# A change to a kernel

A Trainium2 kernel in raw Bass. Each change is traced through the code before it is run; then its result is given, and at the end why.

## The inputs

From the reference program:

~~~python
kernel_name = 'mk_hybrid_d1_jaxref_r8_17b80a'
~~~

The reference program's inputs, by name, type and shape:

~~~text
L0_attn_a_x: float32 [8, 256, 128]
L0_attn_a_norm_w: float32 [128]
L0_attn_a_norm_b: float32 [128]
L0_attn_a_W_in: float32 [512, 128]
L0_attn_a_conv_w: float32 [256, 4]
L0_attn_a_conv_b: float32 [256]
L0_attn_a_W_dt: float32 [256, 256]
L0_attn_a_b_dt: float32 [256]
L0_attn_a_W_B: float32 [16, 256]
L0_attn_a_W_C: float32 [16, 256]
L0_attn_a_D: float32 [256]
L0_attn_a_A_log: float32 [256, 16]
L0_attn_a_W_out: float32 [128, 256]
L0_attn_b_W_attn: float32 [128, 384]
L0_attn_b_b_attn: float32 [384]
L0_attn_b_W_proj: float32 [128, 128]
L0_attn_b_b_proj: float32 [128]
L0_ffn_Wr1: float32 [128, 32]
L0_ffn_br1: float32 [32]
L0_ffn_Wr2: float32 [32, 8]
L0_ffn_br2: float32 [8]
L0_ffn_Ws1: float32 [128, 512]
L0_ffn_bs1: float32 [512]
L0_ffn_Ws2: float32 [512, 128]
L0_ffn_bs2: float32 [128]
L0_ffn_We1: float32 [8, 128, 512]
L0_ffn_be1: float32 [8, 512]
L0_ffn_We2: float32 [8, 512, 128]
L0_ffn_be2: float32 [8, 128]
~~~

## The kernel

This version passes the check below. Parts that the changes do not touch are left out, as marked.

~~~python
from contextlib import ExitStack
import math
import concourse.bass as bass
from concourse import mybir
P = 128
F32 = mybir.dt.float32
BF16 = mybir.dt.bfloat16
U32 = mybir.dt.uint32
ALU = mybir.AluOpType
ACT = mybir.ActivationFunctionType
AX_X = mybir.AxisListType.X
def hybrid_block_kernel(nc, t, out):
    B, S, C = t["L0_attn_a_x"].shape
    T = B * S
    NT = T // P
    NCH, CT = 4, NT // 4
    CW = CT * P
    BPC = CW // S
    DI, NS = t["L0_attn_a_A_log"].shape
    KC = t["L0_attn_a_conv_w"].shape[1]
    NE, _, FI = t["L0_ffn_We1"].shape
    NI = FI // P
    RH = t["L0_ffn_Wr1"].shape[1]
    NH, HD = 16, C // 16
    NG, GH = 4, 4
    QT = S // P
    EPS = 1e-5
    assert C == P and DI == 2 * P and BPC == 2 and QT == 2 and NG * GH == NH
    with ExitStack() as ctx:
        def sb(name, shape, dt=F32):
            return ctx.enter_context(nc.sbuf_tensor(name, shape, dt))
        def sem(name):
            return ctx.enter_context(nc.semaphore(name))
        bank = [ctx.enter_context(nc.psum_tensor(f"bank{i}", [P, 512], F32)) for i in range(8)]
        X = sb("X", [P, NT, C])
        D = sb("D", [P, NT, C])
        U = sb("U", [P, NT, C])
# ... lines 38 to 40 left out
        ident = sb("ident", [P, P])
# ... lines 42 to 44 left out
        stage = sb("stage", [P, 2, CT, C])
        xnT = sb("xnT", [P, 2, CW])
# ... lines 47 to 49 left out
        st_r = sb("st_r", [P, NT])
# ... lines 51 to 81 left out
        NB, UB = -(-((2 * T + NE * (P - 1)) // P) // 4) * 4, 4
# ... lines 83 to 113 left out
        more = w_nat[:, 768:896].rearrange("p (e n) -> p e n", e=NE)
# ... lines 115 to 140 left out
        wat = sb("wat", [P, 3 * C])
        ra = arena[:, 8192:8320].rearrange("p (h i) -> p h i", h=2 * NH)
        rb = arena[:, 8320:8448].rearrange("p (h i) -> p h i", h=2 * NH)
        wqk = sb("wqk", [P, 2 * NH, 32])
        bat = arena[0:1, 9888:9888 + 2 * C]
        rope = arena[:, 10144:10400].rearrange("p (q h i) -> p q h i", q=2, h=2 * NH)
        bra = arena[0:1, 8448:8576].rearrange("p (h i) -> p h i", h=2 * NH)
        brb = arena[0:1, 8576:8704].rearrange("p (h i) -> p h i", h=2 * NH)
# ... lines 149 to 152 left out
        bqk = sb("bqk", [P, 2 * NG])
        bv = sb("bv", [P, C])
        bpj = sb("bpj", [P, C])
        wpj = sb("wpj", [P, C])
        qblk = arena[:, 0:8192].rearrange("p (s g j t) -> p s g j t", s=2, g=NG, j=GH)
        PR = arena[:, 8192:8192 + 3072].rearrange("p (s n) -> p s n", s=2)
        PT = arena[:, 11264:11264 + 3072].rearrange("p (s n) -> p s n", s=2)
        kT = arena[:, 14336:16384].rearrange("p (s g t) -> p s g t", s=2, g=NG)
        va = U[:].rearrange("p n c -> p (n c)").rearrange("p (s q h d) -> p s q h d", s=2, q=QT, h=NH)
        ngm = sb("ngm", [P, 2, QT, GH])
        conv_f = conv[:].rearrange("p s h t -> p (s h t)")
        oT = conv_f[:, 0:2 * S].rearrange("p (s t) -> p s t", s=2)
        rden = sb("rden", [P, 2, QT, GH])
        yat = conv_f[:, 2 * S:4 * S].rearrange("p (s q h d) -> p s q h d", s=2, q=QT, h=NH)
        yT = conv_f[:, 4 * S:6 * S].rearrange("p (s t) -> p s t", s=2)
        ld_x = sem("ld_x")
        ld_a = sem("ld_a")
        ld_f = sem("ld_f")
        ld_b = sem("ld_b")
        n_ld = {"x": 0, "a": 0, "f": 0, "b": 0}
        st_hole = sem("st_hole")
        st_zero = sem("st_zero")
        st_wbc = sem("st_wbc")
        st_tr = sem("st_tr")
        st_cp = sem("st_cp")
        st_const = sem("st_const")
        st_A = sem("st_A")
        st_rope = sem("st_rope")
# ... lines 181 to 187 stand in the diff
            return bass.ds(c * n, n)
        def bcast(ap, n):
            return ap.unsqueeze(ap.ndim).broadcast_to(list(ap.shape) + [n])
        act_steps = sem("act_steps")
        pool_steps = sem("pool_steps")
        def apart(engine, steps=act_steps):
            engine.sem_inc(steps, 1)
        LN = {k: {q: sem(f"{k}_{q}") for q in ("m", "c", "q", "v", "s", "r")} for k in ("ln0", "ln1", "lnf0", "lnb", "lnf1")}
        def ln_vector(v, k, src, dst):
            s = LN[k]
            nc.vector.tensor_reduce(st_sum[:], src, AX_X, ALU.add).then_inc(s["m"], 1)
            v.wait_ge(s["m"], 1)
            nc.vector.tensor_scalar(st_mean[:], st_sum[:], 1.0 / C, None, ALU.mult).then_inc(s["m"], 1)
            v.wait_ge(s["m"], 2)
            nc.vector.tensor_tensor(dst, src, bcast(st_mean[:], C), ALU.subtract).then_inc(s["c"], 1)
            v.wait_ge(s["q"], 1)
            nc.vector.tensor_reduce(st_sum[:], SQ[:].rearrange("p (n c) -> p n c", c=C), AX_X,
                                    ALU.add).then_inc(s["v"], 1)
            v.wait_ge(s["s"], 1)
            nc.vector.reciprocal(st_r[:], st_sd[:]).then_inc(s["r"], 1)
            v.wait_ge(s["r"], 1)
        def ln_scalar(a, k, src):
# ... lines 210 to 213 left out
            nc.scalar.activation(st_sd[:], st_sum[:], ACT.Sqrt, bias=eps_t[:, 0:1], scale=1.0 / C).then_inc(s["s"], 1)
        eps_t = sb("eps_t", [P, 1])
        one_t = sb("one_t", [P, 1])
        m1_st, m1_tr, m1_xn, m1_xz, m1_xe, m1_ze, m1_cd, m1_cv, m1_xc = (
            sem("m1_" + q) for q in ("st", "tr", "xn", "xz", "xe", "ze", "cd", "cv", "xc"))
        m2_mm, m2_ab, m2_ex, m2_re, m2_hi, m2_r, m2_md, m2_st, m2_ln = (
            sem("m2_" + q) for q in ("mm", "ab", "ex", "re", "hi", "r", "md", "st", "ln"))
        m3_dt, m3_dx, m3_a, m3_bb, m3_cb, m3_cs, m3_b, m3_sc, m3_hc, m3_ns, m3_ya, m3_y, m3_o, m3_x = (
            sem("m3_" + q) for q in ("dt", "dx", "a", "bb", "cb", "cs", "b", "sc", "hc", "ns", "ya", "y", "o", "x"))
        FS = {q: sem(f"f_{q}") for q in (
            "st", "tr", "xt", "r1", "r1s", "lg", "g", "ge", "ga", "mk", "pf", "ix", "eb", "py", "pd", "sc",
            "l1", "h", "l2", "x", "ld0", "ld1", "ld2", "ld3", "bt", "bx", "wc", "b1", "bh", "b2", "by", "bd", "so0", "so1", "so2", "so3", "dn")}
# ... lines 226 to 233 stand in the diff
                    step(i, j)
            for j in range(UB):
                step(NB // UB - 1, j)
        def exists(i, j):
            return j < UB or not isinstance(i, int)
        XB, RB = (0, 1, 6, 7), (2, 3, 4, 2)
        def ffn_scalar(a, k, ln):
            f = FS
            ln_scalar(a, ln, D)
            for c in range(NCH):
                a.wait_ge(f["tr"], c + 1 + k * RUN["tr"])
                nc.scalar.activation(xT[:, cols(c)], bank[XB[c]][:], ACT.Copy).then_inc(f["xt"], 1)
            a.wait_ge(f["st"], NCH + k * RUN["st"])
            for q in range(2):
                nc.scalar.activation(pay[:, q, :, 0:C], D[:], ACT.Copy).then_inc(f["py"], 1)
            a.wait_ge(f["ge"], 1 + k * RUN["ge"])
            nc.scalar.activation(gex[:], gex[:], ACT.Exp).then_inc(f["ga"], 1)
            a.wait_ge(f["ge"], 2 + k * RUN["ge"])
            nc.scalar.activation(wk[:, 1, :], wk[:, 0, :], ACT.Exp, scale=1.0 / 2).then_inc(f["ga"], 1)
            with a.Fori(0, NCH // 2) as i:
                for s in range(2):
                    c = 2 * i + s
                    a.wait_ge(f["l2"], c + 1 + k * RUN["l2"])
                    for b in range(NI):
                        a.wait_ge(f["l1"], c * NI + b + 1 + k * RUN["l1"])
                        nc.scalar.activation(hsT[s][:, b, :], bank[b][:], ACT.Silu,
                                             bias=b1s[:, b:b + 1]).then_inc(f["h"], 1)
            def x_out(i, j):
                a.wait_ge(f["bt"], i * UB + j + 1 + UB + k * RUN["bt"])
                nc.scalar.activation(xbT[:, j % UB, :], bank[j % 2][:, 0:P], ACT.Copy).then_inc(f["bx"], 1)
            def hidden(i, j):
                a.wait_ge(f["wc"], i * UB + j + 1 + k * RUN["wc"])
                a.wait_ge(f["b1"], i * UB + j + 1 + k * RUN["b1"])
                for b in range(NI):
                    last = nc.scalar.activation(hbT[:, j % UB, b, :], bank[2 + j % 2][:, b * P:(b + 1) * P], ACT.Silu,
                                                bias=wst[j % UB][:, FI + b:FI + b + 1])
                last.then_inc(f["bh"], 1)
            def step(i, j):
                if exists(i, j + 2):
                    x_out(i, j + 2)
                if exists(i, j + 1):
                    hidden(i, j + 1)
            x_out(0, 0)
            x_out(0, 1)
            hidden(0, 0)
            each_block(a, step)
        def ffn_pool(p, k):
# ... lines 281 to 289 left out
            for n in range(NT):
                for q in range(2):
                    nc.gpsimd.indirect_dma_start(slots[k], bass.IndirectOffsetOnAxis(ap=slot[:, q, n:n + 1], axis=0),
                                                 pay[:, q, n, :], None).then_inc(f["sc"], 16)
            with p.Fori(0, NB // UB) as i:
# ... lines 295 to 301 left out
        def ffn_sync(sp, k):
            f = FS
            sp.wait_ge(f["sc"], 16 * 2 * NT + k * RUN["sc"])
            with sp.Fori(0, NB // UB) as i:
                for u in range(UB):
                    n = i * UB + u
                    sp.wait_ge(f["bt"], n + 1 + k * RUN["bt"])
                    sp.wait_ge(f["bd"], n + 1 + k * RUN["bd"])
                    sp.dma_start(xrow[:, u, :], slots[k][bass.ds(n * P, P), :]).then_inc(f[f"ld{u}"], 16)
            for u in range(UB):
                sp.wait_ge(f[f"so{u}"], 16 * (NB // UB) + 16 + k * RUN["so"])
            yv = results.rearrange("(q n p) c -> p q n c", q=2, p=P)
            for c in range(NCH):
                for q in range(2):
                    sp.dma_start(yin[:, q, c * CT:(c + 1) * CT, :],
                                 yv[:, q, c * CT:(c + 1) * CT, :]).then_inc(f[f"ld{c}"], 16)
        def ffn_vector(v, k, ln):
            f = FS
            ln_vector(v, ln, X[:], D[:])
            for c in range(NCH):
                nc.vector.tensor_tensor(D[:, c * CT:(c + 1) * CT, :], D[:, c * CT:(c + 1) * CT, :],
                                        bcast(st_r[:, c * CT:(c + 1) * CT], C), ALU.mult).then_inc(f["st"], 1)
# ... lines 324 to 413 left out
            def step(i, j):
                if exists(i, j + 1):
                    where(i, j + 1)
                result(i, j)
                if exists(i, j + UB - 1):
                    weights(i, j + UB - 1)
# ... lines 420 to 427 left out
            for c in range(NCH):
                v.wait_ge(f[f"ld{c}"], (k + 1) * RUN["ld"])
                for q in range(2):
                    for n in range(c * CT, (c + 1) * CT):
                        if q:
                            v.wait_ge(f["dn"], n + c * CT + 1 + k * RUN["dn"])
                        nc.vector.scalar_tensor_tensor(out=X[:, n, :], in0=yin[:, q, n, :], scalar=wk[:, 3 - q, n:n + 1],
                                                       in1=X[:, n, :], op0=ALU.mult, op1=ALU.add).then_inc(f["dn"], 1)
            v.wait_ge(f["dn"], 2 * NT + k * RUN["dn"])
            assert g[0] == (k + 1) * RUN["g"]
        def ffn_tensor(pe, k):
            f = FS
            for c in range(NCH):
                pe.wait_ge(f["st"], c + 1 + k * RUN["st"])
                for n in range(CT):
                    last = nc.tensor.transpose(bank[XB[c]][:, n * P:(n + 1) * P], D[:, c * CT + n, :], ident[:])
                last.then_inc(f["tr"], 1)
# ... lines 445 to 469 left out
            def shared2(c):
                pe.wait_ge(f["h"], c * NI + NI + NI + k * RUN["h"])
                pe.wait_ge(f["x"], c + 1 + k * RUN["x"])
                for n in range(CT):
# ... lines 474 to 488 left out
            def turn(i, j):
                pe.wait_ge(f[f"ld{j % UB}"], 16 * (i + j // UB + 1) + k * RUN["ld"])
                pe.wait_ge(f["bx"], i * UB + j + 1 + k * RUN["bx"])
                nc.tensor.transpose(bank[j % 2][:, 0:P], xrow[:, j % UB, 0:C], ident[:]).then_inc(f["bt"], 1)
# ... lines 493 to 508 left out
                                            start=(b == 0), stop=(b == NI - 1))
                last.then_inc(f["b2"], 1)
            def step(i, j):
                if exists(i, j + 2):
                    turn(i, j + 2)
                if exists(i, j + 1):
                    layer1(i, j + 1)
                layer2(i, j)
            turn(0, 0)
# ... lines 518 to 530 stand in the diff
        def probsT(g, kt):
# ... lines 532 to 591 stand in the diff
                nc.vector.reciprocal(rden[:, g % 2, :, :], o[:, :, :, HD]).then_inc(f["rd"], 1)
# ... lines 593 to 664 stand in the diff
                        last = nc.tensor.matmul(bank[6][32 * j:32 * j + 32, kt * P:S], va[:, s, kt, GH * g + j, :],
                                                probsT(g, kt)[:, j, :], start=(kt == 0), stop=(kt == QT - 1),
                                                tile_position=(0, 32 * j), skip_group_check=True)
# ... lines 668 to 735 stand in the diff
            xv = t["L0_attn_a_x"].rearrange("b (q p) c -> p (b q) c", p=P)
            for c in range(NCH):
                sp.dma_start(X[:, c * CT:(c + 1) * CT, :], xv[:, c * CT:(c + 1) * CT, :]).then_inc(ld_x, 16)
            def load(key, s, dst, src, **how):
                sp.dma_start(dst, src, **how).then_inc(s, 16)
                n_ld[key] += 16
            def rows(v):
                return v.rearrange("(a n) -> a n", a=1)
            def column(dst, v, h=1):
                load("a", ld_a, dst, v.rearrange("(h p) -> p h", h=h), allow_slow_non_contiguous=True)
            load("a", ld_a, ident[:], t["c_ident"])
# ... lines 747 to 757 left out
            sp.wait_ge(st_wbc, 1)
# ... lines 759 to 761 left out
            load("b", ld_b, wat[:], t["L0_attn_b_W_attn"])
            load("b", ld_b, rope, t["c_rope"].partition_broadcast(P))
            load("b", ld_b, bat, rows(t["L0_attn_b_b_attn"])[:, 0:2 * C])
            load("b", ld_b, bv[:], t["L0_attn_b_b_attn"][2 * C:3 * C].partition_broadcast(P))
            load("b", ld_b, bpj[:], t["L0_attn_b_b_proj"].partition_broadcast(P))
            load("b", ld_b, wpj[:], t["L0_attn_b_W_proj"])
# ... lines 768 to 780 left out
            load("f", ld_f, br1[:], t["L0_ffn_br1"].rearrange("(p a) -> p a", a=1))
            load("f", ld_f, br2[:], t["L0_ffn_br2"].partition_broadcast(P))
            load("f", ld_f, iota[:], t["c_iota"].partition_broadcast(P))
            load("f", ld_f, iotaP[:], t["c_iotaP"].partition_broadcast(P))
            load("f", ld_f, fresh[:], t["c_fresh"].partition_broadcast(P))
            load("f", ld_f, dest[:], t["c_dest"])
            load("f", ld_f, tri[:], t["c_tri"])
            ffn_sync(sp, 0)
            ffn_sync(sp, 1)
# ... lines 790 to 797 stand in the diff
            pool.sem_inc(m3_hc, 4)
            nc.gpsimd.memset(hole[:, 0:C], 0.0).then_inc(st_hole, 1)
            nc.gpsimd.memset(hole[:, C:SW], float(4 * T)).then_inc(st_hole, 1)
            pool.wait_ge(st_hole, 2)
            half = NB // 2
            for u in range(UB):
                nc.gpsimd.dma_start(slots[u // 2].rearrange("(n p) w -> p n w", p=P)[:, u % 2 * half:(u % 2 + 1) * half, :],
                                    hole[:].unsqueeze(1).broadcast_to([P, half, SW])).then_inc(FS[f"so{u}"], 16)
            nc.gpsimd.memset(wbc_n, 0.0).then_inc(st_wbc, 1)
# ... lines 807 to 811 left out
            nc.gpsimd.memset(wqk[:], 0.0).then_inc(st_zero, 1)
# ... lines 813 to 816 left out
            nc.gpsimd.tensor_copy(identb[:], ident[:]).then_inc(st_const, 1)
            nc.gpsimd.tensor_copy(sel[:], sel_f).then_inc(st_const, 1)
            pool.wait_ge(ld_b, LOADED_B)
            nc.gpsimd.tensor_copy(cmask[:].rearrange("p (j k) -> p j k", k=P),
                                  cmask_f.unsqueeze(1).broadcast_to([P, 512 // P, P])).then_inc(st_const, 1)
            pool.wait_ge(ld_b, LOADED_B)
            n = 0
            for w, wa, wb, o in ((wat[:, 0:2 * C], ra, rb, wqk[:, :, 0:HD]),
                                 (bat, bra, brb, bqk_r[:, :, 0:HD])):
                p = w.shape[0]
                pair = w.rearrange("p (h i two) -> p h i two", h=2 * NH, two=2)
                turned = o.rearrange("p h (i two) -> p h i two", two=2)
                cos, sin = rope[0:p, 0, :, :], rope[0:p, 1, :, :]
                for first, second, op in ((0, 1, ALU.subtract), (1, 0, ALU.add)):
                    nc.gpsimd.tensor_tensor(wa, pair[:, :, :, first], cos, ALU.mult).then_inc(st_rope, 1)
                    nc.gpsimd.tensor_tensor(wb, pair[:, :, :, second], sin, ALU.mult).then_inc(st_rope, 1)
                    n += 2
                    pool.wait_ge(st_rope, n)
                    nc.gpsimd.tensor_tensor(turned[:, :, :, first], wa, wb, op).then_inc(st_rope, 1)
                    n += 1
                    pool.wait_ge(st_rope, n)
            with pool.Fori(0, NCH) as c:
                for n in range(NS):
                    pool.wait_ge(m3_cs, c * NS + n + 1 + 2)
                    for h in range(2):
                        k = 2 * n + h
                        pool.wait_ge(m3_sc, c * 2 * NS + k + 1 + NR)
                        nc.gpsimd.tensor_tensor(hst[:, k % NR, :], hst[:, k % NR, :], Csb[:, n % 2, :],
                                                ALU.mult).then_inc(m3_hc, 1)
            pool.wait_ge(m3_x, 2 * NCH)
            nc.gpsimd.memset(arena[:, 0:8192], 0.0).then_inc(st_qz, 1)
            nc.gpsimd.memset(va, 0.0).then_inc(st_qz, 1)
            pool.wait_ge(st_qz, 2)
            nc.gpsimd.memset(va[:, :, :, :, HD:HD + 1], 1.0).then_inc(st_qz, 1)
            ffn_pool(pool, 0)
            ffn_pool(pool, 1)
        @block.scalar
        def _(act):
            act.sem_inc(m1_xe, 4)
            act.sem_inc(m1_ze, 2)
            act.sem_inc(m1_xc, 4)
            act.sem_inc(m2_ab, 4)
            act.sem_inc(m2_hi, 2)
            act.sem_inc(m3_cs, 2)
# ... lines 861 to 867 stand in the diff
            ln_scalar(act, "ln1", D)
            act.wait_ge(ld_a, LOADED_A)
            with act.Fori(0, NCH // 2) as i:
                for s in range(2):
                    c = 2 * i + s
                    act.wait_ge(m1_tr, c + 1 + 2)
                    nc.scalar.activation(xnT[:, s, :], bank[6 + s][:], ACT.Identity, bias=nb[:, 0:1],
                                         scale=nw[:, 0:1]).then_inc(m1_xn, 1)
                    act.wait_ge(m1_cv, 2 * c + 2)
                    for h in range(2):
                        act.wait_ge(m1_xz, 4 * c + h + 1)
                        nc.scalar.activation(xpad[:, s, h, :, KC - 1:KC - 1 + S],
                                             bank[2 * s + h][:].rearrange("p (b t) -> p b t", b=BPC),
                                             ACT.Copy).then_inc(m1_xe, 1)
# ... lines 882 to 891 left out
            nc.scalar.activation(Am[:], Am[:], ACT.Exp).then_inc(st_A, 1)
            with act.Fori(0, NCH // 2) as i:
                for s in range(2):
                    c = 2 * i + s
                    for h in range(2):
                        act.wait_ge(m2_mm, 3 * c + h + 1)
                        apart(act)
                        nc.scalar.activation(dt_[:, h, cols(c)], bank[2 * s + h][:], ACT.Abs,
                                             bias=bdt[:, h:h + 1]).then_inc(m2_ab, 1)
                    act.wait_ge(m2_mm, 3 * c + 3)
                    apart(act)
                    nc.scalar.activation(BCs[:, cols(c)], bank[4 + s][:], ACT.Copy).then_inc(m2_hi, 1)
                    for h in range(2):
                        act.wait_ge(m2_ab, 2 * c + h + 1 + 4)
                        apart(act)
                        nc.scalar.activation(dt_[:, h, cols(c)], dt_[:, h, cols(c)], ACT.Exp,
                                             scale=-1.0).then_inc(m2_ex, 1)
            act.wait_ge(m2_ex, 2 * NCH)
            for h in range(2):
                nc.scalar.activation(dt_[:, h, :], dt_[:, h, :], ACT.Ln, bias=one_t[:, 0:1]).then_inc(m2_ln, 1)
            with act.Fori(0, NCH) as c:
                act.wait_ge(st_A, 2)
                for n in range(NS):
                    act.wait_ge(m3_cb, c * NS + n + 1)
                    act.wait_ge(m3_hc, c * 2 * NS + 2 * n + 2)
                    nc.scalar.activation(Csb[:, n % 2, :], bank[2 + n % 2][:], ACT.Copy).then_inc(m3_cs, 1)
                    for h in range(2):
# ... lines 919 to 922 left out
                        nc.scalar.activation(decay[:, k % NR, :, 1:S],
                                             dt_[:, h, cols(c)].rearrange("p (b t) -> p b t", b=BPC)[:, :, 1:S],
                                             ACT.Exp, scale=Am[:, h, n:n + 1]).then_inc(m3_a, 1)
# ... lines 926 to 928 left out
        @block.vector
        def _(v):
            v.sem_inc(m1_cv, 4)
            v.sem_inc(m2_re, 4)
            v.sem_inc(m2_r, 2)
            v.sem_inc(m3_sc, NR)
            v.sem_inc(m3_b, 4)
            v.sem_inc(m3_ya, 2)
# ... lines 937 to 944 stand in the diff
            v.wait_ge(LN["ln0"]["r"], 2)
            ln_vector(v, "ln1", U[:], D[:])
            for n, dst in enumerate((winT[:].rearrange("p a b -> p (a b)"), wdtT[:].rearrange("p a b c -> p (a b c)"),
                                     wboT[:].rearrange("p a b -> p (a b)"))):
                v.wait_ge(st_tr, n + 1)
                nc.vector.tensor_copy(dst, bank[n][:, 0:dst.shape[1]]).then_inc(st_cp, 1)
            v.wait_ge(ld_a, LOADED_A)
            with v.Fori(0, NCH // 2) as i:
                for s in range(2):
                    c = 2 * i + s
                    v.wait_ge(m1_tr, c + 1)
                    nc.vector.tensor_tensor(stage[:, s, :, :], D[:, chunk(c), :], bcast(st_r[:, chunk(c)], C),
                                            ALU.mult).then_inc(m1_st, 1)
                for s in range(2):
                    c = 2 * i + s
                    for k in range(KC):
                        for h in range(2):
                            src = xpad[:, s, h, :, k:k + S]
                            dst = conv[:, s, h, :].rearrange("p (b t) -> p b t", b=BPC)
                            if k == 0:
                                v.wait_ge(m1_xe, 2 * c + h + 1 + 4)
                                v.wait_ge(m1_xc, 2 * c + h + 1)
                                nc.vector.tensor_scalar(dst, src, cw[:, h, 0:1], cb[:, h:h + 1], ALU.mult,
                                                        ALU.add).then_inc(m1_cd, 1)
                                continue
                            v.wait_ge(m1_cd, c * (2 * KC - 2) + 2 * k + h - 1)
                            last = nc.vector.scalar_tensor_tensor(out=dst, in0=src, scalar=cw[:, h, k:k + 1], in1=dst,
                                                                  op0=ALU.mult, op1=ALU.add)
# ... lines 973 to 978 left out
            nc.vector.tensor_copy(bqk[:], bank[6][:, 0:2 * NG]).then_inc(st_bqc, 1)
            v.wait_ge(st_A, 1)
            nc.vector.tensor_scalar(Am[:], Am[:], -1.0, None, ALU.mult).then_inc(st_A, 1)
            with v.Fori(0, NCH // 2) as i:
                for s in range(2):
                    c = 2 * i + s
                    for h in range(2):
                        v.wait_ge(m2_ab, 2 * c + h + 1 + 4)
                        nc.vector.tensor_scalar(dtx[:, h, cols(c)], bank[2 * s + h][:], bdt[:, h:h + 1], 0.0, ALU.add,
# ... lines 988 to 997 left out
            with v.Fori(0, NCH) as c:
                for h in range(2):
                    v.wait_ge(m2_ln, h + 1)
                    nc.vector.tensor_tensor(dt_[:, h, cols(c)], dt_[:, h, cols(c)], dtx[:, h, cols(c)], ALU.add)\
                        .then_inc(m3_dt, 1)
                for h in range(2):
                    v.wait_ge(m3_dt, 2 * c + h + 1)
                    nc.vector.tensor_tensor(dtx[:, h, cols(c)], dt_[:, h, cols(c)], xc[:, h, cols(c)], ALU.mult)\
# ... lines 1006 to 1015 left out
                for k in range(2 * NS):
# ... lines 1017 to 1021 left out
                    nc.vector.tensor_tensor_scan(hst[:, k % NR, :], decay[:, k % NR, :, :].rearrange("p b t -> p (b t)"),
                                                 inp[:, k % NR, :], 0.0, ALU.mult, ALU.add).then_inc(m3_sc, 1)
                for h in range(2):
                    v.wait_ge(m3_ns, c * 2 * NS + 2 * NS - 1 + h + NR)
                    nc.vector.scalar_tensor_tensor(out=ybuf[:, h, :], in0=xc[:, h, cols(c)], scalar=Dv[:, h:h + 1],
                                                   in1=bank[4 + h][:], op0=ALU.mult, op1=ALU.add).then_inc(m3_ya, 1)
# ... lines 1028 to 1032 left out
                nc.vector.tensor_tensor(U[:, chunk(c), :], bank[6][:].rearrange("p (n c) -> p n c", c=C),
                                        U[:, chunk(c), :], ALU.add).then_inc(m3_x, 1)
# ... lines 1035 to 1043 left out
        def _(pe):
# ... lines 1045 to 1051 left out
            pe.sem_inc(AS["ot"], 2)
# ... lines 1053 to 1068 left out
            with pe.Fori(0, NCH // 2) as i:
# ... lines 1070 to 1075 left out
                for s in range(2):
                    c = 2 * i + s
                    pe.wait_ge(m1_xn, c + 1)
                    for e in range(4):
                        if e < 2:
                            dst = bank[2 * s + e]
                            pe.wait_ge(m1_xe, 2 * c + e + 1)
                        else:
                            dst = bank[4 + e - 2]
# ... lines 1085 to 1149 left out
def _constants():
    import numpy as np
    P, NS, NE, NH, HD = 128, 16, 8, 16, 8
# ... lines 1153 to 1183 left out
~~~

## The check

Each version is built for the chip and then run in the instruction-level simulator with its race detector on. The run must end, and the outputs must be finite and agree with the reference within bounds. A version can fail by a data race, a semaphore race, a deadlock, NaN or inf, wrong values, a read of memory that it has not written, or a refusal by the build. The simulator fills memory that was never written with NaN and refuses most reads of bytes that still belong to an earlier tile.

## Change 1, to the kernel above

~~~diff
--- before.py
+++ after.py
@@ -181,7 +181,7 @@
         st_bq = sem("st_bq")
         st_bqc = sem("st_bqc")
         st_qz = sem("st_qz")
-        s_out = sem("s_out")
+        out_done = sem("out_done")
         def chunk(c, n=CT):
             return bass.ds(c * n, n)
         def cols(c, n=CW):
@@ -226,8 +226,8 @@
         RUN = dict(st=NCH, tr=NCH, xt=NCH, r1=NCH, r1s=NCH, lg=NCH, g=2 * NT + 26, ge=2, ga=2, mk=1, pf=2, ix=1, eb=1,
                    py=2, pd=2, sc=16 * 2 * NT, l1=NCH * NI, h=NCH * NI, l2=NCH, x=NCH + 1, ld=16 * (NB // UB + 2), bt=NB, bx=NB, wc=NB,
                    b1=NB, bh=NB, b2=NB, by=NB, bd=NB, so=16 * NB // UB, dn=2 * NT)
-        AS = {q: sem(f"a_{q}") for q in ("st", "tr", "ln", "q", "k", "v", "ve", "s", "m", "se", "t", "te", "o", "oe",
-                                         "ot", "rd", "y", "yt", "ye", "p", "x", "xb")}
+        AS = {q: sem(f"a_{q}") for q in ("st", "tr", "q", "k", "v", "s", "m", "sa", "sv", "t", "ta", "tv", "o", "oe",
+                                         "ot", "rd", "y", "yt", "p", "xb")}
         def each_block(engine, step):
             with engine.Fori(0, NB // UB - 1) as i:
                 for j in range(UB):
@@ -518,13 +518,42 @@
             turn(0, 1)
             layer1(0, 0)
             each_block(pe, step)
-        KU = QU = NG // 2
-        SU, TU = KU + 3 * NG, QU + 3 * NG
+        SQ0, SK0 = 6, 8
+        TX, TV, TY, TP = 3, 7, 14, 15
         HQ = [(0, 0, GH), (1, 0, GH // 2), (1, GH // 2, GH // 2)]
-        def s_bank(s, u):
-            return bank[(SU * s + u) % 4]
-        def t_bank(u):
-            return bank[4 + u % 2]
+        def s_unit(g, r):
+            return (0, 3 * (g - 2) + r) if g >= 2 else (-1, 10 + 3 * g + r)
+        def t_unit(g, r):
+            return (0, 4, 8, 11)[g] + r
+        def owners(units, dve):
+            n, outs = {"v": 0, "a": 0}, []
+            for u in range(units):
+                who = "v" if u in dve else "a"
+                n[who] += 1
+                outs.append((who, n[who]))
+            return outs, n
+        S_OUT, S_N = owners(16, (SQ0, SQ0 + 1))
+        T_OUT, T_N = owners(16, (0, 1, 4, 5, TV, 8, 9, 11, 12, TP))
+        CREDIT = {"sa": S_N["a"] - 8, "ta": T_N["a"] - 1, "tv": T_N["v"] - 1}
+        def s_out(b, u):
+            who, n = S_OUT[u]
+            return AS["s" + who], (b + 1) * S_N[who] + n
+        def t_out(b, u):
+            who, n = T_OUT[u]
+            return AS["t" + who], (b + 1) * T_N[who] + n
+        def s_free(b, u):
+            return s_out(b, u - 4) if u >= 4 else s_out(b - 1, u + 12)
+        def t_free(b, u):
+            return t_out(b, u - 2) if u >= 2 else t_out(b - 1, u + 14)
+        def exps_done(b, g):
+            step, u = s_unit(g, 2)
+            return s_out(b + step, u)
+        def each_batch(engine, step):
+            with engine.Fori(0, B // 2 - 1) as i:
+                for s in range(2):
+                    step(2 * i + s, s, True)
+            step(B - 2, 0, True)
+            step(B - 1, 1, False)
         def probs(s, g, qt):
             kw = (qt + 1) * P
             return PR[:, g % 2, GH * P * qt:GH * P * qt + GH * kw].rearrange("p (j k) -> p j k", k=kw)
@@ -532,60 +561,105 @@
             qw = S - kt * P
             at = 0 if kt == 0 else GH * S
             return PT[:, g % 2, at:at + GH * qw].rearrange("p (j q) -> p j q", q=qw)
+        def pt_part(g, r):
+            return (probsT(g, 0)[:, :, 0:P], probsT(g, 0)[:, :, P:S], probsT(g, 1))[r]
         def attention_scalar(a):
             f = AS
             ln_scalar(a, "lnb", D)
-            def exps(b, s, g):
+            def exps(b, g):
                 a.wait_ge(f["t"], b * 3 * NG + 3 * g + 3)
                 for r, (qt, j0, nj) in enumerate(HQ):
                     a.wait_ge(f["m"], b * 3 * NG + 3 * g + r + 1)
                     kw = (qt + 1) * P
                     for j in range(nj):
-                        last = nc.scalar.activation(probs(s, g, qt)[:, j0 + j, :],
-                                                    s_bank(s, KU + 3 * g + r)[:, j * kw:(j + 1) * kw], ACT.Exp,
+                        last = nc.scalar.activation(probs(0, g, qt)[:, j0 + j, :],
+                                                    bank[s_unit(g, r)[1] % 4][:, j * kw:(j + 1) * kw], ACT.Exp,
                                                     bias=ngm[:, g % 2, qt, j0 + j:j0 + j + 1])
-                    last.then_inc(f["se"], 1)
-            def o_out(b, s, g):
+                    last.then_inc(f["sa"], 1)
+            def pt_out(b, g):
+                a.wait_ge(f["o"], b * NG + g + 1)
+                a.wait_ge(f["t"], b * 3 * NG + 3 * g + 3 + 6)
+                nc.scalar.activation(pt_part(g, 2), bank[4 + t_unit(g, 2) % 2][:].rearrange("p (j q) -> p j q", q=P),
+                                     ACT.Copy).then_inc(f["ta"], 1)
+            def o_out(b, g):
                 a.wait_ge(f["ot"], b * NG + g + 1)
                 a.wait_ge(f["o"], b * NG + g + 1 + 2)
                 nc.scalar.activation(oT[:, g % 2, :], bank[6][:, 0:S], ACT.Copy).then_inc(f["oe"], 1)
-            with a.Fori(0, B // 2) as i:
-                for s in range(2):
-                    b = 2 * i + s
-                    a.wait_ge(f["tr"], b + 1)
-                    nc.scalar.activation(xnT[:, s, 0:S], bank[7][:, 0:S], ACT.Copy).then_inc(f["ln"], 1)
-                    for u in range(KU):
-                        a.wait_ge(f["k"], b * KU + u + 1)
-                        for w in range(2):
-                            g = 2 * u + w
-                            last = nc.scalar.activation(kT[:, s, g, :], s_bank(s, u)[:, w * S:(w + 1) * S],
-                                                        ACT.Identity, bias=bqk[:, NG + g:NG + g + 1])
-                        last.then_inc(f["se"], 1)
-                    exps(b, s, 0)
-                    exps(b, s, 1)
-                    exps(b, s, 2)
-                    o_out(b, s, 0)
-                    exps(b, s, 3)
-                    for g in range(1, NG):
-                        o_out(b, s, g)
-                    a.wait_ge(f["yt"], b + 1)
-                    nc.scalar.activation(yT[:, s, :], bank[7][:, 0:S], ACT.Copy).then_inc(f["ye"], 1)
+            def x_out(b, s):
+                a.wait_ge(f["tr"], b + 1)
+                nc.scalar.activation(xnT[:, s, 0:S], bank[4 + TX % 2][:, 0:S], ACT.Copy).then_inc(f["ta"], 1)
+            def k_out(b, s):
+                for u in range(NG // 2):
+                    a.wait_ge(f["k"], b * (NG // 2) + u + 1)
+                    for w in range(2):
+                        g = 2 * u + w
+                        last = nc.scalar.activation(kT[:, s, g, :], bank[(SK0 + u) % 4][:, w * S:(w + 1) * S],
+                                                    ACT.Identity, bias=bqk[:, NG + g:NG + g + 1])
+                    last.then_inc(f["sa"], 1)
+            def step(b, s, more):
+                exps(b, 1)
+                pt_out(b, 0)
+                if more:
+                    x_out(b + 1, 1 - s)
+                else:
+                    a.wait_ge(*t_out(b, TX - 1))
+                    a.sem_inc(f["ta"], 1)
+                exps(b, 2)
+                o_out(b, 0)
+                pt_out(b, 1)
+                exps(b, 3)
+                o_out(b, 1)
+                pt_out(b, 2)
+                o_out(b, 2)
+                if more:
+                    k_out(b + 1, 1 - s)
+                pt_out(b, 3)
+                o_out(b, 3)
+                if more:
+                    exps(b + 1, 0)
+                a.wait_ge(f["yt"], b + 1)
+                nc.scalar.activation(yT[:, s, :], bank[4 + TY % 2][:, 0:S], ACT.Copy).then_inc(f["ta"], 1)
+            x_out(0, 0)
+            k_out(0, 0)
+            exps(0, 0)
+            each_batch(a, step)
         def attention_vector(v):
             f = AS
             ln_vector(v, "lnb", X[:], D[:])
-            def maxima(b, s, g):
-                v.wait_ge(f["se"], b * SU + 3 * g + 3)
+            def rows_out(b, s):
+                nc.vector.tensor_tensor(stage[:, s, 0:QT, :], D[:, chunk(b, QT), :], bcast(st_r[:, chunk(b, QT)], C),
+                                        ALU.mult).then_inc(f["st"], 1)
+            def maxima(b, g):
+                step, u = s_unit(g, 2)
+                v.wait_ge(*exps_done(b if g >= 2 else b - 1, (g - 2) % NG))
                 for r, (qt, j0, nj) in enumerate(HQ):
                     v.wait_ge(f["s"], b * 3 * NG + 3 * g + r + 1)
-                    sc = s_bank(s, KU + 3 * g + r)[:].rearrange("p (j k) -> p j k", j=nj)
+                    sc = bank[s_unit(g, r)[1] % 4][:].rearrange("p (j k) -> p j k", j=nj)
                     nc.vector.tensor_reduce(ngm[:, g % 2, qt, j0:j0 + nj], sc, AX_X, ALU.max,
                                             negate=True).then_inc(f["m"], 1)
-            def pt_out(b, s, g):
+            def pt_out(b, g):
                 v.wait_ge(f["o"], b * NG + g + 1)
-                for r, dst in enumerate((probsT(g, 0)[:, :, 0:P], probsT(g, 0)[:, :, P:S], probsT(g, 1))):
+                for r in range(2):
                     v.wait_ge(f["t"], b * 3 * NG + 3 * g + r + 1 + 6)
-                    nc.vector.tensor_copy(dst, t_bank(QU + 3 * g + r)[:].rearrange("p (j q) -> p j q", q=P))\
-                        .then_inc(f["te"], 1)
+                    nc.vector.tensor_copy(pt_part(g, r),
+                                          bank[4 + t_unit(g, r) % 2][:].rearrange("p (j q) -> p j q", q=P))\
+                        .then_inc(f["tv"], 1)
+            def q_out(b, s):
+                for u in range(NG // 2):
+                    v.wait_ge(f["q"], b * (NG // 2) + u + 1)
+                    for j in range(GH):
+                        r = slice(32 * j, 32 * j + 32)
+                        last = nc.vector.tensor_tensor(
+                            qblk[r, s, 2 * u:2 * u + 2, j, :],
+                            bank[(SQ0 + u) % 4][r, :].rearrange("p (w t) -> p w t", w=2),
+                            bcast(bqk[r, 2 * u:2 * u + 2], S), ALU.add)
+                    last.then_inc(f["sv"], 1)
+            def v_out(b, s):
+                v.wait_ge(f["v"], b + 1)
+                nc.vector.tensor_tensor(
+                    va[:, s, :, :, 0:HD], bank[4 + TV % 2][:, 0:S].rearrange("p (q h d) -> p q h d", q=QT, h=NH),
+                    bv[:].rearrange("p (h d) -> p h d", h=NH).unsqueeze(1).broadcast_to([P, QT, NH, HD]),
+                    ALU.add).then_inc(f["tv"], 1)
             def norm(b, s, g):
                 v.wait_ge(f["ot"], b * NG + g + 1 + 2)
                 o = bank[7][:, (g % 2) * S:(g % 2 + 1) * S].rearrange("p (qt j d) -> p qt j d", qt=QT, j=GH)
@@ -593,72 +667,74 @@
                 v.wait_ge(f["rd"], b * NG + g + 1)
                 nc.vector.tensor_tensor(yat[:, s, :, GH * g:GH * (g + 1), :], o[:, :, :, 0:HD],
                                         bcast(rden[:, g % 2, :, :], HD), ALU.mult).then_inc(f["y"], 1)
-            with v.Fori(0, B // 2) as i:
-                for s in range(2):
-                    b = 2 * i + s
-                    nc.vector.tensor_tensor(stage[:, s, 0:QT, :], D[:, chunk(b, QT), :], bcast(st_r[:, chunk(b, QT)], C),
-                                            ALU.mult).then_inc(f["st"], 1)
-                for s in range(2):
-                    b = 2 * i + s
-                    for u in range(QU):
-                        v.wait_ge(f["q"], b * QU + u + 1)
-                        for j in range(GH):
-                            r = slice(32 * j, 32 * j + 32)
-                            last = nc.vector.tensor_tensor(
-                                qblk[r, s, 2 * u:2 * u + 2, j, :], t_bank(u)[r, :].rearrange("p (w t) -> p w t", w=2),
-                                bcast(bqk[r, 2 * u:2 * u + 2], S), ALU.add)
-                        last.then_inc(f["te"], 1)
-                    v.wait_ge(f["v"], b + 1)
-                    nc.vector.tensor_tensor(
-                        va[:, s, :, :, 0:HD], bank[6][:, 0:S].rearrange("p (q h d) -> p q h d", q=QT, h=NH),
-                        bv[:].rearrange("p (h d) -> p h d", h=NH).unsqueeze(1).broadcast_to([P, QT, NH, HD]),
-                        ALU.add).then_inc(f["ve"], 1)
-                    maxima(b, s, 0)
-                    maxima(b, s, 1)
-                    pt_out(b, s, 0)
-                    maxima(b, s, 2)
-                    pt_out(b, s, 1)
-                    maxima(b, s, 3)
-                    norm(b, s, 0)
-                    pt_out(b, s, 2)
-                    norm(b, s, 1)
-                    pt_out(b, s, 3)
-                    norm(b, s, 2)
-                    norm(b, s, 3)
-                    v.wait_ge(f["p"], b + 1)
-                    xb = X[:, chunk(b, QT), :]
-                    nc.vector.tensor_tensor(xb, bank[7][:, S:2 * S].rearrange("p (q c) -> p q c", q=QT), xb,
-                                            ALU.add).then_inc(f["x"], 1)
-                    v.wait_ge(f["x"], b + 1 + 1)
-                    nc.vector.tensor_tensor(xb, xb, bpj[:].unsqueeze(1).broadcast_to([P, QT, C]),
-                                            ALU.add).then_inc(f["xb"], 1)
+            def step(b, s, more):
+                pt_out(b, 0)
+                maxima(b, 2)
+                pt_out(b, 1)
+                maxima(b, 3)
+                norm(b, s, 0)
+                if more:
+                    v_out(b + 1, 1 - s)
+                else:
+                    v.wait_ge(*t_out(b, 5))
+                    v.sem_inc(f["tv"], 1)
+                pt_out(b, 2)
+                if more:
+                    q_out(b + 1, 1 - s)
+                norm(b, s, 1)
+                pt_out(b, 3)
+                norm(b, s, 2)
+                if more:
+                    maxima(b + 1, 0)
+                norm(b, s, 3)
+                if more:
+                    maxima(b + 1, 1)
+                if more and not (isinstance(b, int) and b + 2 >= B):
+                    rows_out(b + 2, s)
+                v.wait_ge(f["p"], b + 1)
+                xb = X[:, chunk(b, QT), :]
+                nc.vector.tensor_tensor(xb, bank[4 + TP % 2][:, 0:S].rearrange("p (q c) -> p q c", q=QT), xb,
+                                        ALU.add).then_inc(f["tv"], 1)
+                v.wait_ge(*t_out(b, TP))
+                nc.vector.tensor_tensor(xb, xb, bpj[:].unsqueeze(1).broadcast_to([P, QT, C]),
+                                        ALU.add).then_inc(f["xb"], 1)
+            rows_out(0, 0)
+            rows_out(1, 1)
+            q_out(0, 0)
+            v_out(0, 0)
+            maxima(0, 0)
+            maxima(0, 1)
+            each_batch(v, step)
             v.wait_ge(f["xb"], B)
         def attention_tensor(pe):
             f = AS
             def scores(b, s, g):
                 for r, (qt, j0, nj) in enumerate(HQ):
-                    u = KU + 3 * g + r
+                    step, u = s_unit(g, r)
                     kw = (qt + 1) * P
-                    pe.wait_ge(f["se"], b * SU + u + 1)
+                    if g == 0 and r == 0:
+                        pe.wait_ge(*s_out(b - 1, SQ0 + 1))
+                        pe.wait_ge(f["sa"], ((b - 1) + 1) * S_N["a"] + S_OUT[SK0 + 1][1])
+                    pe.wait_ge(*s_free(b + step, u))
                     for j in range(nj):
-                        nc.tensor.matmul(s_bank(s, u)[:, j * kw:(j + 1) * kw], qblk[:, s, g, j0 + j, qt * P:(qt + 1) * P],
+                        nc.tensor.matmul(bank[u % 4][:, j * kw:(j + 1) * kw], qblk[:, s, g, j0 + j, qt * P:(qt + 1) * P],
                                          kT[:, s, g, 0:kw], start=(j == 0), stop=False)
-                    diag = s_bank(s, u)[:].rearrange("p (j k) -> p j k", j=nj)[:, :, qt * P:(qt + 1) * P]
+                    diag = bank[u % 4][:].rearrange("p (j k) -> p j k", j=nj)[:, :, qt * P:(qt + 1) * P]
                     nc.tensor.matmul(diag, identb[:], cmask[:, 0:nj * P].rearrange("p (j k) -> p j k", j=nj),
                                      start=False, stop=True).then_inc(f["s"], 1)
             def transposes(b, s, g):
                 for r, (qt, kt) in enumerate(((0, 0), (1, 0), (1, 1))):
                     if r < 2:
-                        pe.wait_ge(f["se"], b * SU + KU + 3 * g + (1, 3)[r] + 4)
-                    pe.wait_ge(f["te"], b * TU + QU + 3 * g + r + 1)
+                        step, u = s_unit(g, (0, 2)[r])
+                        pe.wait_ge(*s_out(b + step, u))
+                    pe.wait_ge(*t_free(b, t_unit(g, r)))
                     for j in range(GH):
-                        last = nc.tensor.transpose(t_bank(QU + 3 * g + r)[:, j * P:(j + 1) * P],
+                        last = nc.tensor.transpose(bank[4 + t_unit(g, r) % 2][:, j * P:(j + 1) * P],
                                                    probs(s, g, qt)[:, j, kt * P:(kt + 1) * P], ident[:])
                     last.then_inc(f["t"], 1)
             def pv(b, s, g):
-                pe.wait_ge(f["te"], b * TU + QU + 3 * g + 3 + 2)
-                if g == 0:
-                    pe.wait_ge(f["ve"], b + 1)
+                pe.wait_ge(*t_out(b, t_unit(g, 1)))
+                pe.wait_ge(*t_out(b, t_unit(g, 2)))
                 pe.wait_ge(f["oe"], b * NG + g + 1)
                 for kt in range(QT):
                     for j in range(GH):
@@ -668,68 +744,80 @@
                 last.then_inc(f["o"], 1)
             def o_transposes(b, s, g):
                 pe.wait_ge(f["oe"], b * NG + g + 1 + 1)
-                if g > 0:
-                    pe.wait_ge(f["y"], b * NG + g)
+                pe.wait_ge(f["y"], b * NG + g + 1)
                 for qt in range(QT):
                     at = (g % 2) * S + qt * P
                     last = nc.tensor.transpose(bank[7][:, at:at + P], oT[:, g % 2, qt * P:(qt + 1) * P], ident[:])
                 last.then_inc(f["ot"], 1)
-            with pe.Fori(0, B // 2) as i:
-                for s in range(2):
-                    b = 2 * i + s
-                    pe.wait_ge(f["st"], b + 1)
-                    pe.wait_ge(f["x"], b + 1)
-                    for q in range(QT):
-                        last = nc.tensor.transpose(bank[7][:, q * P:(q + 1) * P], stage[:, s, q, :], ident[:])
-                    last.then_inc(f["tr"], 1)
-                    pe.wait_ge(f["ln"], b + 1)
-                    for u in range(QU):
-                        pe.wait_ge(f["te"], b * TU + u + 1)
-                        for w in range(2):
-                            last = nc.tensor.matmul(t_bank(u)[:, w * S:(w + 1) * S],
-                                                    wqk[:, GH * (2 * u + w):GH * (2 * u + w + 1), :],
-                                                    xnT[:, s, 0:S], start=True, stop=True)
-                        last.then_inc(f["q"], 1)
-                    for u in range(KU):
-                        pe.wait_ge(f["se"], b * SU + u + 1)
-                        for w in range(2):
-                            h0 = NH + GH * (2 * u + w)
-                            last = nc.tensor.matmul(s_bank(s, u)[:, w * S:(w + 1) * S], wqk[:, h0:h0 + GH, :],
-                                                    xnT[:, s, 0:S], start=True, stop=True)
-                        last.then_inc(f["k"], 1)
-                    pe.wait_ge(f["oe"], b * NG + 1)
-                    for q in range(QT):
-                        last = nc.tensor.matmul(bank[6][:, q * P:(q + 1) * P], xnT[:, s, q * P:(q + 1) * P],
-                                                wat[:, 2 * C:3 * C], start=True, stop=True)
-                    last.then_inc(f["v"], 1)
-                    pe.wait_ge(f["te"], b * TU + QU + 2)
-                    pe.wait_ge(f["se"], b * SU + KU + 4)
-                    scores(b, s, 0)
-                    scores(b, s, 1)
-                    transposes(b, s, 0)
-                    scores(b, s, 2)
-                    pv(b, s, 0)
-                    transposes(b, s, 1)
-                    scores(b, s, 3)
-                    o_transposes(b, s, 0)
-                    pv(b, s, 1)
-                    transposes(b, s, 2)
-                    o_transposes(b, s, 1)
-                    pv(b, s, 2)
-                    transposes(b, s, 3)
-                    o_transposes(b, s, 2)
-                    pv(b, s, 3)
-                    o_transposes(b, s, 3)
-                    pe.wait_ge(f["y"], b * NG + NG)
-                    for q in range(QT):
-                        last = nc.tensor.transpose(bank[7][:, q * P:(q + 1) * P],
-                                                   yat[:, s, q, :, :].rearrange("p h d -> p (h d)"), ident[:])
-                    last.then_inc(f["yt"], 1)
-                    pe.wait_ge(f["ye"], b + 1)
-                    for q in range(QT):
-                        last = nc.tensor.matmul(bank[7][:, S + q * P:S + (q + 1) * P], yT[:, s, q * P:(q + 1) * P],
-                                                wpj[:], start=True, stop=True)
-                    last.then_inc(f["p"], 1)
+            def x_transposes(b, s, first=False):
+                pe.wait_ge(f["st"], b + 1)
+                if not first:
+                    pe.wait_ge(*t_free(b - 1, TX))
+                for q in range(QT):
+                    last = nc.tensor.transpose(bank[4 + TX % 2][:, q * P:(q + 1) * P], stage[:, s, q, :], ident[:])
+                last.then_inc(f["tr"], 1)
+            def project(b, s, u0, what, first_head, first=False):
+                for u in range(NG // 2):
+                    if not first:
+                        pe.wait_ge(*s_free(b - 1, u0 + u))
+                    for w in range(2):
+                        h0 = first_head + GH * (2 * u + w)
+                        last = nc.tensor.matmul(bank[(u0 + u) % 4][:, w * S:(w + 1) * S], wqk[:, h0:h0 + GH, :],
+                                                xnT[:, s, 0:S], start=True, stop=True)
+                    last.then_inc(what, 1)
+            def values(b, s, first=False):
+                pe.wait_ge(f["ta"], T_N["a"] if first else t_out(b - 1, TX)[1])
+                if not first:
+                    pe.wait_ge(*t_free(b - 1, TV))
+                for q in range(QT):
+                    last = nc.tensor.matmul(bank[4 + TV % 2][:, q * P:(q + 1) * P], xnT[:, s, q * P:(q + 1) * P],
+                                            wat[:, 2 * C:3 * C], start=True, stop=True)
+                last.then_inc(f["v"], 1)
+            def step(b, s, more):
+                transposes(b, s, 0)
+                scores(b, s, 2)
+                if more:
+                    x_transposes(b + 1, 1 - s)
+                pv(b, s, 0)
+                transposes(b, s, 1)
+                scores(b, s, 3)
+                o_transposes(b, s, 0)
+                pv(b, s, 1)
+                if more:
+                    values(b + 1, 1 - s)
+                transposes(b, s, 2)
+                if more:
+                    project(b + 1, 1 - s, SQ0, f["q"], 0)
+                o_transposes(b, s, 1)
+                pv(b, s, 2)
+                if more:
+                    project(b + 1, 1 - s, SK0, f["k"], NH)
+                transposes(b, s, 3)
+                o_transposes(b, s, 2)
+                pv(b, s, 3)
+                if more:
+                    scores(b + 1, 1 - s, 0)
+                o_transposes(b, s, 3)
+                if more:
+                    scores(b + 1, 1 - s, 1)
+                pe.wait_ge(f["y"], b * NG + NG + 1)
+                pe.wait_ge(*t_free(b, TY))
+                for q in range(QT):
+                    last = nc.tensor.transpose(bank[4 + TY % 2][:, q * P:(q + 1) * P],
+                                               yat[:, s, q, :, :].rearrange("p h d -> p (h d)"), ident[:])
+                last.then_inc(f["yt"], 1)
+                pe.wait_ge(*t_out(b, TY))
+                for q in range(QT):
+                    last = nc.tensor.matmul(bank[4 + TP % 2][:, q * P:(q + 1) * P], yT[:, s, q * P:(q + 1) * P],
+                                            wpj[:], start=True, stop=True)
+                last.then_inc(f["p"], 1)
+            x_transposes(0, 0, first=True)
+            values(0, 0, first=True)
+            project(0, 0, SQ0, f["q"], 0, first=True)
+            project(0, 0, SK0, f["k"], NH, first=True)
+            scores(0, 0, 0)
+            scores(0, 0, 1)
+            each_batch(pe, step)
         block = ctx.enter_context(nc.Block())
         @block.sync
         def _(sp):
@@ -790,8 +878,8 @@
             ov = out.rearrange("b (q p) c -> p (b q) c", p=P)
             for c in range(NCH):
                 sp.wait_ge(FS["dn"], 2 * (c + 1) * CT + RUN["dn"])
-                sp.dma_start(ov[:, c * CT:(c + 1) * CT, :], X[:, c * CT:(c + 1) * CT, :]).then_inc(s_out, 16)
-            sp.wait_ge(s_out, 16 * NCH)
+                sp.dma_start(ov[:, c * CT:(c + 1) * CT, :], X[:, c * CT:(c + 1) * CT, :]).then_inc(out_done, 16)
+            sp.wait_ge(out_done, 16 * NCH)
         LOADED_A, LOADED_F, LOADED_B = n_ld["a"], n_ld["f"], n_ld["b"]
         @block.gpsimd
         def _(pool):
@@ -861,7 +949,8 @@
             act.sem_inc(FS["h"], NI)
             act.sem_inc(FS["bx"], 2)
             act.sem_inc(FS["bh"], 2)
-            act.sem_inc(AS["se"], 4)
+            act.sem_inc(AS["sa"], CREDIT["sa"])
+            act.sem_inc(AS["ta"], CREDIT["ta"])
             act.sem_inc(AS["oe"], 1)
             act.wait_ge(st_zero, 8)
             ln_scalar(act, "ln0", U)
@@ -937,8 +1026,8 @@
             v.sem_inc(FS["x"], 2)
             v.sem_inc(FS["by"], UB)
             v.sem_inc(FS["bd"], UB)
-            v.sem_inc(AS["te"], 2)
-            v.sem_inc(AS["x"], 1)
+            v.sem_inc(AS["tv"], CREDIT["tv"])
+            v.sem_inc(AS["y"], 1)
             v.wait_ge(ld_x, 16 * NCH)
             ln_vector(v, "ln0", X[:], U[:])
             nc.vector.tensor_tensor(U[:], U[:], bcast(st_r[:], C), ALU.mult).then_inc(LN["ln0"]["r"], 1)
~~~

### Trace

**Step 1. The diff, hunk by hunk.**
- `s_out` the semaphore becomes `out_done`; the name `s_out` becomes a function.
- `AS` drops ln, ve, se, te, x and ye; it gains sa, sv, ta, tv.
- New unit tables: 16 S units per batch on `bank[u % 4]`, 16 T units on `bank[4 + u % 2]`, plus owners, credits and `each_batch`.
- `attention_scalar`: takes PT part 2, the x copy, the k copy and yT, with work for b+1 inside step b.
- `attention_vector`: PT parts 0 and 1, q, v, maxima, norm, and the X add from bank 5.
- `attention_tensor`: the same skew; values move from bank 6 to bank 5, the x and y transposes from bank 7 to banks 5 and 4.
- `sync`: `out_done`. Credits: sa, ta on ScalarE; tv, y on VectorE.

**Step 2. Sizes and tables.** BPC = 2 and QT = 2 give S = 256, CW = 512, CT = 4, NT = 16, B = 8. `s_unit`: g2 is 0–2, g3 is 3–5, q 6–7, k 8–9, next g0 10–12, next g1 13–15. VectorE owns 6 and 7, so S_N is v 2, a 14. ScalarE numbers: 0–5 → 1–6, 8 → 7, 9 → 8, 10–15 → 9–14. `t_unit`: 0–2, x 3, 4–6, v 7, 8–10, 11–13, y 14, p 15. VectorE order 0,1,4,5,7,8,9,11,12,15 → 1–10; ScalarE order 2,3,6,10,13,14 → 1–6. Credits: sa 6, ta 5, tv 9.

**Step 3. Do the credits fit the prologue?** Virtual batch −1 skips S units 0–5: 6 credits, then `k_out` gives 7, 8 and `exps(0, 0)` 9–11. sv starts at 0; `q_out` gives 1, 2. `x_out(0, 0)` lifts ta from 5 to 6, which is what `T_N["a"] if first` waits for. `v_out(0, 0)` lifts tv from 9 to 10. The first `transposes` waits ta ≥ 6 for unit 0 and tv ≥ 10 for unit 1, so values in bank 5 are read before unit 1 overwrites them. `y` gets credit 1 and every y wait that stood before is raised by one, so their meaning is kept; `o_transposes` now waits at g = 0 too, which the credit meets in batch 0.

**Step 4. Does each engine increment in unit order?** ScalarE sa in step b: `exps(b,1)` 13–15 of b−1, then g2, g3, `k_out`, `exps(b+1,0)`: matches. ta: pt 2, x 3, pt 6, 10, 13, y 14: matches. VectorE tv: 0,1,4,5,7,8,9,11,12,15: matches. TensorE issue order is S 0–15 and T 0–15 as well.

**Step 5. Prologue, can it block?** TensorE: x transposes (st 1), values (ta 6), q, k, `scores(0,0,0)` waits sv 2, sa 8, then frees sv 1, sv 2, sa 7. `scores(0,0,1)` unit 14 waits sa 9, from `exps(0,0)` after `maxima(0,0)`. Those maxima wait `exps_done(-1, 2)`, sa 3, met by credit; `maxima(0,1)` waits 6, also met. ScalarE's `exps` keeps its old wait on `t`; the line giving `t` its credit is left out, but unchanged waits use offset 6. It moves.

**Step 6. First-use writes without waits.** `first=True` skips waits on banks 0–3 and 5. Could an earlier reader remain? The `st` wait comes first; VectorE raises `st` after `ln_vector`, which waits for ScalarE's `q`. The Trainium skill's PSUM page calls the ScalarE and VectorE queues strict FIFO, so earlier readers are behind that chain.

**Step 7. Middle trip, b = 3, s = 1.** Unit 0 of T waits ta 24 − 6 + 6 = 24 (yT of b = 2: (2+1)·6+6 = 24), unit 1 tv 40. Unit 2 waits tv 41. `x_transposes(4)`, bank 5, waits `t_out(3,1)` tv 42. `pv(3,0)` waits tv 42 and ta 25. Unit 5 waits ta 26, `x_out(4)`; unit 6 waits tv 43. Values, bank 5, wait tv 44. Unit 9 waits tv 45, `v_out(4)`. VectorE reaches it after `norm(3,0)`, which needs `o_transposes(3,0)`, issued before values. No cycle.

**Step 8. S banks in that trip.** Unit 6 waits unit 2, unit 7 unit 3, units 8, 9 units 4, 5, all `exps`. TensorE's q project needs `exps(b,3)` r 0, which needs `maxima(b,3)`; VectorE issues that before `v_out` and `q_out`. Units 10, 11 wait sv, 12–15 sa. Each exp waits `m`, so the release by ScalarE also covers VectorE's read of the same bank.

**Step 9. The removed `ve`, `ln`, `x` and `ye` waits.** Who orders `pv` after `v_out(b)`? tv ≥ 10(b+1)+2 exceeds v_out's number 10b+5. `project` reads xnT after `values` waited for `x_out`. The X read in bank 5 is covered by unit 1 of the next batch waiting tv `(b+1)·10+10`; yT by `t_out(b, TY)`, which also covers unit 13 in bank 5, both on ta.

**Step 10. SBUF reuse.** PR: `exps(b+1,0)` waits t ≥ 12(b+1)+3, less 6 = 12b+9, the g2 transposes. PT part 2 on ScalarE has the same `o` wait as parts 0, 1, and all write separate slices. ngm slot 0 for `maxima(b+1,0)` waits `s_out(b, 2)`. `stage[s]` for b+2 was read in step b−1, and VectorE has since waited for later `s` counts; matmuls complete in program order, as the skill's TensorE page says. qblk, kT and va slots 1−s were last read by batch b−1, before the awaited q, k, v.

**Step 11. Banks 6 and 7.** Bank 6 holds only PV output, guarded by `oe`. In bank 7, `o_transposes(b,g)` waits y ≥ 4b+g+1, so the norm of g−1, also across batches, has finished reading the other half. yT's transpose waits y ≥ 4b+5, the norm of g 3.

**Step 12. End of step b.** TensorE: scores(b+1,0), o_transposes 3, scores(b+1,1). The last needs `exps(b+1,0)`, which follows `o_out(b,3)` and `maxima(b+1,0)`; that maxima precedes `norm(b,3)`. `yT` follows the exps. Everything advances.

**Step 13. The last batches.** The loop runs i = 0..2, b = 0..5, then step(6,0,True) and step(7,1,False). `rows_out` reaches 7 at b = 5 and is skipped at b = 6. In step 7, ScalarE waits ta 49, then `sem_inc` gives 50; VectorE waits tv 84, then 85. The skill warns that a sequencer increment does not wait for engine work; each wait on the engine's own previous increment closes that. With x missing, unit 5 reuses bank 5 after unit 1: `pv(7,0)` waited tv 82. Unit 9 after unit 5: `pv(7,1)` waited tv 84. Nobody needs sa or sv beyond this.

**Step 14. Legality and names.** ScalarE and VectorE read PSUM into SBUF; outputs stay within a bank. Inner `step, u` is local in each helper. `s_out` as semaphore is replaced at both printed uses. There are two fewer semaphores.

**Step 15. Weighing.** No fault follows from the printed lines. The riskiest new access is bank 5 in the last batch, where x and v units are absent; `pe.wait_ge(*t_out(b, t_unit(g, 1)))` in `pv` closes it. The remaining risk lies in left-out credit lines. The forecast is a pass.

Verdict before the run: it passes the check (chance of passing: 88 in 100).

### Result

The version passed the check.

## Why change 1 passed

A near version failed with a semaphore race:

~~~text
SemaphoreRace: PE (I-5868) waits for semaphore $227 a_ta >= 49, which can be met by Activation (I-1926) (incremented it to 49) and also by Activation (I-1927) (incremented it to 50): on hardware the wait may pass after either.
~~~

From that version to this one:

~~~diff
--- before.py
+++ after.py
@@ -603,4 +603,5 @@
                     x_out(b + 1, 1 - s)
                 else:
+                    a.wait_ge(*t_out(b, TX - 1))
                     a.sem_inc(f["ta"], 1)
                 exps(b, 2)
@@ -676,4 +677,5 @@
                     v_out(b + 1, 1 - s)
                 else:
+                    v.wait_ge(*t_out(b, 5))
                     v.sem_inc(f["tv"], 1)
                 pt_out(b, 2)
~~~

The easiest place to break is the last batch, b = 7, where no x or v copy exists and a bare `sem_inc` stands in for each. `pt_out(7, 0)` takes `ta` to 8·6 + 1 = 49 when its copy completes, and the stand-in takes it to 50. `a.wait_ge(*t_out(b, TX - 1))` holds the stand-in until 49 has arrived.

The near version lacks that wait. Its message says `a_ta >= 49` can be met by I-1926 or by I-1927, the increments to 49 and 50. These fit the PT copy and the stand-in. The PE wait I-5868 is likely `pe.wait_ge(*t_out(b, t_unit(g, 2)))` in `pv(7, 0)`; `t_free(7, 4)` asks for 49 as well. Had the stand-in landed first, `pv` could have read the third PT part before it was written.

The rule is in the message. The Trainium skill's PSUM page gives the mechanism: a sequencer instruction waits only for earlier ones to be dispatched, not completed.

On VectorE unit 5 gives `tv` 8·10 + 4 = 84, the stand-in 85, with `v.wait_ge(*t_out(b, 5))` between. A version lacking that line alone was not run. In real trips the increment rides on the copy itself, so no stand-in is needed.

On a chip. No chip run of this version is shown, and a pass in the simulator leaves that open.

The trace in hindsight. The forecast was right. Step 13 decided it: it took the stand-in increments as sequencer instructions and closed them with each engine's wait on its own previous increment, at `ta` 49 then 50 and `tv` 84 then 85. Both pairs recount correctly, as do the middle-trip values of step 7 (24, 40, 41, 42, 25, 26, 43, 44, 45) and the prologue credits of step 3.

Step 15 ranked bank 5 reuse as riskiest, while the near version failed for want of the `ta` wait that step 13 names. Step 5 rested on the left-out credit for `t`, and step 10 uses that credit as 6; the clean run settles that doubt for the checker.

To carry over. When a skipped piece of work is replaced by a bare `sem_inc` to keep a count, check that the bare increment is ordered after the engine's previous engine-attached increment of that semaphore, as a wait on the same engine does here, or after every wait for that lower value, since another engine may be waiting for exactly that value.
